# A change to a kernel

A Trainium2 kernel in raw Bass. Each change is traced through the code before it is run; then its result is given, and at the end why.

## The inputs

From the reference program:

~~~python
kernel_name = 'mk_adaln_ffn_d2_seqx_r4_e2e80c'
~~~

The reference program's inputs, by name, type and shape:

~~~text
x: float32 [32, 64, 1024]
cond_512: float32 [32, 128]
L0_cond_weights: float32 [4, 64, 64, 3]
L0_cond_biases: float32 [4, 64]
L0_cond_mod_w: float32 [4, 64, 128]
L0_cond_mod_b: float32 [4, 64]
L0_ffn_A: float32 [64, 16, 1024]
L0_ffn_B: float32 [64, 1024, 16]
L0_ffn_Wr: float32 [64, 1024]
L1_cond_weights: float32 [4, 64, 64, 3]
L1_cond_biases: float32 [4, 64]
L1_cond_mod_w: float32 [4, 64, 128]
L1_cond_mod_b: float32 [4, 64]
L1_ffn_qweight: int32 [128, 1024]
L1_ffn_scales: float32 [1024, 1]
L1_ffn_zeros: float32 [1024, 1]
L1_ffn_bias: float32 [1024]
~~~

## The kernel

This version passes the check below. Parts that the changes do not touch are left out, as marked.

~~~python
from contextlib import ExitStack
import numpy as np
import concourse.bass as bass
import concourse.mybir as mybir
F32 = mybir.dt.float32
F32R = mybir.dt.float32r
I32 = mybir.dt.int32
ALU = mybir.AluOpType
ACT = mybir.ActivationFunctionType
AX = mybir.AxisListType
class Buffers:
    pass
B, C, D = 32, 64, 1024
STYLE = 128
P = 128
NPAIR = B // 2
H = D // 2
# ... lines 18 to 23 stand in the diff
SCALE = 1.0 / float(np.sqrt(C * TAPS ** 2))
# ... lines 25 to 27 left out
AHEAD = 3
SLOTS = 3
FIRST, END = NPAIR, 2 * NPAIR
def program(nc, t):
    with ExitStack() as outer:
        def sem(name):
            return outer.enter_context(nc.semaphore(name))
        def tensor(stack, name, shape, dt):
            return stack.enter_context(nc.sbuf_tensor(name, shape, dt))
        conv_ps = [outer.enter_context(nc.psum_tensor(f"conv_ps{i}", [P, 512], F32)) for i in range(2)]
        fold_ps = [outer.enter_context(nc.psum_tensor(f"fold_ps{i}", [P, 512], F32)) for i in range(2)]
        prod_ps = [outer.enter_context(nc.psum_tensor(f"prod_ps{i}", [P, 512], F32)) for i in range(2)]
        turn_ps = [outer.enter_context(nc.psum_tensor(f"turn_ps{i}", [P, 512], F32)) for i in range(2)]
        ident = tensor(outer, "ident", [P, P], F32)
        spread = tensor(outer, "spread", [P, 3, C], F32)
# ... lines 43 to 47 left out
        style_tab = tensor(outer, "style_tab", [P, LAYERS, B], F32)
# ... lines 49 to 51 left out
        x_in = [tensor(outer, f"x_in{a}", [P, H + 1], F32) for a in range(2)]
        x_scratch = nc.dram_tensor("x_after_first", [NPAIR, P, D], F32, kind="Internal").ap()
        S = Buffers()
        S.link = sem("link")
        S.edges_clear = sem("edges_clear")
        S.edges_loaded = sem("edges_loaded")
        S.ident_ready = sem("ident_ready")
        S.eps_ready = sem("eps_ready")
        S.pool_link = sem("pool_link")
        S.style_loaded, S.taps_loaded, S.cols_loaded = sem("style_loaded"), sem("taps_loaded"), sem("cols_loaded")
        S.w1_loaded, S.f3_loaded, S.w2_loaded = sem("w1_loaded"), sem("f3_loaded"), sem("w2_loaded")
        S.down_loaded, S.up_loaded, S.turn_loaded = sem("down_loaded"), sem("up_loaded"), sem("turn_loaded")
        S.down_blurred, S.up_blurred, S.turn_blurred = sem("down_blurred"), sem("up_blurred"), sem("turn_blurred")
        S.hi = {g: sem(f"hi_{g}") for g in ("w1", "f3", "f2", "turn", "w2", "down")}
# ... lines 66 to 75 stand in the diff
        S.inner_ready = sem("inner_ready")
        S.root_ready = sem("root_ready")
        S.bias4_ready = sem("bias4_ready")
        S.edge_ready = sem("edge_ready")
        S.edge_done = sem("edge_done")
        S.edges_done = sem("edges_done")
        S.fold3_done = sem("fold3_done")
        S.fold_in_hi = sem("fold_in_hi")
        S.fold_in_ready = sem("fold_in_ready")
        S.fold3_ready = sem("fold3_ready")
        S.fold2_done = sem("fold2_done")
# ... lines 87 to 94 stand in the diff
        S.fold2_hi = sem("fold2_hi")
        S.xin_loaded0 = sem("xin_loaded0")
        S.xin_loaded1 = sem("xin_loaded1")
        S.layer1_done = sem("layer1_done")
        S.xin_hi = sem("xin_hi")
        S.xin_split = sem("xin_split")
        S.cond_ready = sem("cond_ready")
        S.layer1_scaled = sem("layer1_scaled")
        S.layer1_hi = sem("layer1_hi")
        S.layer1_ready = sem("layer1_ready")
# ... lines 105 to 111 stand in the diff
        S.gated_turned = sem("gated_turned")
        S.hgt_ready = sem("hgt_ready")
        S.out_done = sem("out_done")
        S.top_max = sem("top_max")
        S.exp_ready = sem("exp_ready")
        S.hgt_hi = sem("hgt_hi")
        S.tail = sem("tail")
        S.res_loaded = sem("res_loaded")
        S.slot_loaded = [sem(f"slot_loaded{k}") for k in range(SLOTS)]
        S.rowsum_done = sem("rowsum_done")
# ... lines 122 to 128 stand in the diff
        S.ident_clear = sem("ident_clear")
        S.spread_ready = sem("spread_ready")
        S.y_stored = sem("y_stored")
        S.last_stored = sem("last_stored")
        S.quant_ready = sem("quant_ready")
        S.nibble_ready = sem("nibble_ready")
        S.b_hi_ready = sem("b_hi_ready")
        S.b_lo_ready = sem("b_lo_ready")
        S.a_loaded = [sem(f"a_loaded{k}") for k in range(KT)]
        S.b_loaded = [sem(f"b_loaded{k}") for k in range(KT)]
# ... lines 139 to 142 left out
        def link(v, ins):
            link_count[0] += 1
            ins.then_inc(S.link, 1)
            v.wait_ge(S.link, link_count[0])
# ... lines 147 to 157 left out
        def setup_inputs(stack, L, s):
            T = lambda n, s: tensor(stack, f"L{L}_{n}", s, F32)
# ... lines 160 to 165 stand in the diff
            T = lambda n, s: tensor(stack, f"L{L}_{n}", s, F32)
# ... lines 167 to 170 left out
        def setup_down(stack, L, s):
            T = lambda n, s: tensor(stack, f"L{L}_{n}", s, F32)
            s.down_three = T("down_three", [P, 4, C])
            s.down_raw, s.down_sum = T("down_raw", [P, 4, C]), T("down_sum", [P, 2, C])
        def setup_up(stack, L, s):
            T = lambda n, s: tensor(stack, f"L{L}_{n}", s, F32)
# ... lines 177 to 242 left out
        def tile_hi(L, s, group):
            hi, _, raw = tile_group(s, group)
            scale = SCALE if group in ("w1", "f3", "w2") else 1.0
            nc.scalar.activation(hi, raw, ACT.Identity, scale=scale).then_inc(S.hi[group], 1)
        def raw_lo(v, L, s, group):
            hi, lo, raw = tile_group(s, group)
            v.wait_ge(S.hi[group], L + 1)
            nc.vector.scalar_tensor_tensor(out=lo, in0=raw, scalar=SCALE, in1=hi.bitcast(F32), op0=ALU.mult, op1=ALU.subtract).then_inc(S.lo[group], 1)
# ... lines 251 to 254 left out
        def act_down(act, L, s):
            act.wait_ge(S.down_blurred, L + 1)
            nc.scalar.activation(down_T[:, :, :], s.down[:, 1:4, :], ACT.Identity).then_inc(S.down_ready, 1)
        def act_root(act, L, s):
            act.wait_ge(S.squares_done, L + 1)
            if L == 0:
                act.wait_ge(S.eps_ready, 1)
            nc.scalar.activation(s.root[:, :], tables_ps[L][:, 256:256 + LAYERS * B], ACT.Sqrt, bias=eps_col[:, 0:1],
                                 scale=SCALE * SCALE).then_inc(S.root_ready, 1)
# ... lines 264 to 304 left out
# ... lines 305 to 313 stand in the diff
            v.wait_ge(S.style_done, L + 1)
            v.wait_ge(S.cols_loaded, 16 * (L + 1))
# ... lines 316 to 321 stand in the diff
# ... lines 322 to 420 left out
        def at(tab, c, a, bufs):
            n = 2 * c + a - bufs.first_sample
            return tab[:, n:n + 1] if isinstance(n, int) else tab[:, bass.ds(n, 1)]
# ... lines 424 to 440 left out
        def act_fold_start(act, c, bufs, first=False):
# ... lines 442 to 454 left out
        def pe_fold3(pe, c, bufs, first=False):
# ... lines 456 to 469 left out
        def act_fold3(act, c, bufs, first=False):
            act.wait_ge(S.fold3_done, c + 1)
            if not first or bufs.first_sample:
                act.wait_ge(S.fold2_done, c)
            if first and bufs.first_sample:
                act.wait_ge(S.lo["f2"], 2)
            act.nop(nofuse=True)
            for a in range(2):
                nc.scalar.activation(bufs.r_hi[:, :, a, :], fold3_out(a), ACT.Identity, scale=at(scale2, c, a, bufs)).then_inc(S.fold3_hi, 1)
        def dve_fold3(v, c, bufs):
            v.wait_ge(S.fold3_hi, 2 * c + 2)
            for a in range(2):
                nc.vector.scalar_tensor_tensor(out=bufs.r_lo[:, :, a, :], in0=fold3_out(a), scalar=at(scale2, c, a, bufs),
                                               in1=bufs.r_hi[:, :, a, :].bitcast(F32), op0=ALU.mult, op1=ALU.subtract).then_inc(S.fold3_ready, 1)
        FOLD2 = [(0, 0, 0), (2, 0, 1), (4, 0, 2), (1, 1, 1), (3, 1, 2)]
        def pe_fold2(pe, c, bufs, first=False):
# ... lines 486 to 497 left out
        def act_fold2(act, c, bufs, first=False):
# ... lines 499 to 508 left out
        def dve_fold2(v, c, bufs):
# ... lines 510 to 514 left out
# ... lines 515 to 527 stand in the diff
        def pe_layer1(pe, c, a, bufs, first=False):
            pe.wait_ge(S.xin_split, 2 * c + a + 1)
            if first:
                pe.wait_ge(S.lo["w1"], bufs.first_sample // B + 1)
            if not first or bufs.first_sample:
                pe.wait_ge(S.cond_out, 2 * c + a - 1)
            cut = lambda w: (lambda i: w[a][:, i:i + H])
            products(conv_ps[a][:, :], (0, 1), tiles(w1_hi), tiles(w1_lo), cut(bufs.x_hi), cut(bufs.x_lo)).then_inc(S.layer1_done, 1)
        def act_layer1(act, c, a, bufs):
            act.wait_ge(S.layer1_done, 2 * c + a + 1)
            act.nop(nofuse=True)
            ps, hi = conv_ps[a], bufs.h_hi[a]
            nc.scalar.activation(ps[:, :], ps[:, :], ACT.Identity, bias=at(bias1, c, a, bufs), scale=at(scale1, c, a, bufs)).then_inc(S.layer1_scaled, 1)
            act.wait_ge(S.layer1_scaled, 2 * c + a + 1)
            nc.scalar.activation(hi[0:C, 1:H + 1], ps[0:C, :], ACT.Identity)
            nc.scalar.activation(hi[C:P, 2:H + 2], ps[C:P, :], ACT.Identity).then_inc(S.layer1_hi, 1)
        def dve_layer1(v, c, a, bufs):
            v.wait_ge(S.layer1_hi, 2 * c + a + 1)
            low(bufs.h_lo[a][0:C, 1:H + 1], conv_ps[a][0:C, :], bufs.h_hi[a][0:C, 1:H + 1])
            low(bufs.h_lo[a][C:P, 2:H + 2], conv_ps[a][C:P, :], bufs.h_hi[a][C:P, 2:H + 2]).then_inc(S.layer1_ready, 1)
# ... lines 548 to 572 left out
        def pe_turn(pe, f, bufs, packed):
            for a in range(2):
                pe.wait_ge(S.cond_ready, 2 * f + a + 1)
                for j in range(4):
                    cols = slice(j, H, 4) if packed else slice(j * P, (j + 1) * P)
                    last = nc.tensor.transpose(turn_ps[a][:, j * P:(j + 1) * P], bufs.cond[:, a, cols], ident[:, :])
                last.then_inc(S.turned, 1)
        def act_turn(act, f, bufs):
            for a in range(2):
                act.wait_ge(S.turned, 2 * f + a + 1)
                nc.scalar.activation(bufs.xt_hi[:, :, a * C:(a + 1) * C], turn_ps[a][:, :].rearrange("p (k o) -> p k o", k=KT),
                                     ACT.Identity).then_inc(S.xt_hi, 1)
        def dve_turn(v, f, bufs):
            for a in range(2):
# ... lines 587 to 621 stand in the diff
        def pe_adapter_out(pe, f, bufs, n, first=False):
            pe.wait_ge(S.hgt_ready, 2 * f + 2)
            cols = slice(n * 512, (n + 1) * 512)
# ... lines 625 to 640 left out
        def dve_route(v, f, bufs):
            V = nc.vector
            n = [0]
            def step(ins):
                n[0] += 1
# ... lines 646 to 653 stand in the diff
            step(V.max(bufs.top[:, 8:16], bufs.rest[:, :]))
# ... lines 655 to 658 left out
            step(V.tensor_reduce(bufs.norm[:, 0:1], bufs.gate[:, :], AX.X, ALU.add))
# ... lines 660 to 669 stand in the diff
                low(bufs.xt_lo[:, 4 * n:4 * n + 4, :], turn_ps[n][:, :].rearrange("p (k o) -> p k o", k=4),
                    bufs.xt_hi[:, 4 * n:4 * n + 4, :]).then_inc(S.hgt_ready, 1)
        def dve_first_residual(v, f, bufs):
            v.wait_ge(S.res_loaded, 16 * (f + 1))
            for n in range(2):
                cols = slice(n * 512, (n + 1) * 512)
# ... lines 676 to 678 left out
        def pe_rowsum(pe, f, bufs, ps):
            pe.wait_ge(S.sums_reduced, f - NPAIR + 1)
            for a in range(2):
                to_rows = spread[:, 1 - a:3 - a, :].rearrange("p t o -> p (t o)")
                last = nc.tensor.matmul(ps[:, 0:1], to_rows, bufs.sums[:, a:a + 1], start=(a == 0), stop=(a == 1))
            last.then_inc(S.rowsum_done, 1)
# ... lines 685 to 694 stand in the diff
                last = nc.tensor.matmul(prod_ps[n][:, :], bufs.xt_lo[:, k, :], bufs.quant[:, k, cols], start=False, stop=(k == KT - 1))
            last.then_inc(S.out_done, 1)
        def dve_rowsum(v, f, bufs, ps):
            v.wait_ge(S.rowsum_done, f - NPAIR + 1)
            nc.vector.tensor_scalar(bufs.neg_sum[:, :], ps[:, 0:1], -1.0, None, ALU.mult).then_inc(S.rowsum_read, 1)
        def dve_second_residual(v, f, bufs, last=False):
# ... lines 701 to 713 left out
            if not last:
                v.wait_ge(S.x1_ready, 2 * f + 3)
                nc.vector.tensor_tensor(bufs.res[:, :], bufs.res[:, :], bufs.scaled[:, :], ALU.add).then_inc(S.y_ready, 1)
        set0, set1 = Buffers(), Buffers()
        conv = Buffers()
        conv_buffers(conv)
# ... lines 720 to 730 stand in the diff
        buf0.neg_max, buf0.norm = T0("neg_max", [P, 1]), T0("norm", [P, 3])
        buf0.cond = T0("cond0", [P, 2, H])
# ... lines 733 to 736 left out
        buf0.b_hi = T0("b_hi", [P, KT, D], F32R)
        with ExitStack() as stage:
            setup_inputs(stage, 0, set0)
# ... lines 740 to 746 stand in the diff
        buf0.xt, buf0.res = T0("xt0", [P, KT, 2, P], F32R), T0("res0", [P, D])
# ... lines 748 to 754 stand in the diff
        buf1 = [level_buffers(conv, 1) for _ in range(SLOTS)]
# ... lines 756 to 759 left out
        with ExitStack() as stage:
            setup_turn(stage, 1, set1)
# ... lines 762 to 771 stand in the diff
        def act_chunks(act, first, end, loaded, raw, hi, ready):
            for k in range(first, end):
                act.wait_ge(loaded[k], 16)
                nc.scalar.activation(hi[:, k, :], raw[:, k, :], ACT.Identity).then_inc(ready, 1)
# ... lines 776 to 787 left out
        def dve_nibbles(v, first, end):
            for k in range(first, end):
                if k >= 2:
                    v.wait_ge(S.quant_ready, k - 1)
                nc.vector.tensor_scalar(nibble[k % 2][:, :], packed[:, :], 4 * k, 15, ALU.logical_shift_right, ALU.bitwise_and).then_inc(S.nibble_ready, 1)
# ... lines 793 to 796 left out
        def sp_load(sp, c, first):
            src = x_pairs if first else x_scratch
            for a in range(2):
                rows = src[c if first else c - NPAIR, a * C:(a + 1) * C, :]
# ... lines 801 to 805 left out
        def _(sp):
            first_loads(sp, 0, set0)
            sp.dma_start(set0.cols[:, :], t["L0_cols"]).then_inc(S.cols_loaded, 16)
            sp_load(sp, 0, True)
# ... lines 810 to 816 stand in the diff
# ... lines 817 to 819 left out
# ... lines 820 to 826 stand in the diff
            sp.dma_start(set1.f3_raw[:, :], t["L1_f3"]).then_inc(S.f3_loaded, 16)
            sp.dma_start(set1.cols[:, :], t["L1_cols"]).then_inc(S.cols_loaded, 16)
# ... lines 829 to 836 left out
# ... lines 837 to 843 stand in the diff
# ... lines 844 to 860 left out
        def _(pool):
# ... lines 862 to 876 left out
# ... lines 877 to 884 stand in the diff
# ... lines 885 to 892 left out
# ... lines 893 to 899 stand in the diff
            for group in ("turn", "down"):
                blurred_lo(pool, 1, set1, group)
            pool.wait_ge(S.x1_ready, 2 * NPAIR + 1)
# ... lines 903 to 910 left out
            def store_output(f, slot):
                pool.wait_ge(S.y_ready, f - NPAIR + 1)
                pool.dma_start(out_pairs[f - NPAIR], buf1[slot].res[:, :]).then_inc(S.y_stored, 16)
# ... lines 914 to 919 stand in the diff
                    f = SLOTS * n + (FIRST + j)
# ... lines 921 to 933 left out
        def _(pe):
# ... lines 935 to 950 left out
            def first_step(i, first, conv=buf0):
                c = i + 1
                second = conv is not buf0
                pe_layer1(pe, c, 0, conv, second)
# ... lines 955 to 963 stand in the diff
                pe_cond(pe, c, 0, conv)
                pe_gated_turn(pe, i, buf0)
# ... lines 966 to 972 stand in the diff
# ... lines 973 to 975 left out
# ... lines 976 to 982 stand in the diff
                pe_adapter_out(pe, f, buf0, n)
            slot = lambda f: buf1[f % SLOTS]
# ... lines 985 to 991 stand in the diff
# ... lines 992 to 999 left out
# ... lines 1000 to 1018 stand in the diff
            pe.wait_ge(S.quant_ready, KT)
# ... lines 1020 to 1024 left out
            def second_step(i, bufs):
                c = i + AHEAD
                pe_layer1(pe, c, 0, bufs)
                pe.wait_ge(S.rowsum_read, i - NPAIR + 1)
                pe_turn(pe, i, bufs, True)
                pe_layer1(pe, c, 1, bufs)
                pe_fold3(pe, c, bufs)
                pe_quant(pe, i, 0, bufs)
                pe_fold2(pe, c, bufs)
                pe_quant(pe, i, 1, bufs)
                pe_rowsum(pe, i, bufs, turn_ps[0])
                pe_cond(pe, c, 0, bufs)
                pe_cond(pe, c, 1, bufs)
            with pe.Fori(0, (END - FIRST - 1 - AHEAD) // SLOTS) as n:
                for j in range(SLOTS):
                    second_step(SLOTS * n + (FIRST + 1 + j), buf1[(FIRST + 1 + j) % SLOTS])
# ... lines 1041 to 1070 stand in the diff
                act.wait_ge(S.w2_loaded, 16 * (L + 1))
                tile_hi(L, s, "w2")
                tile_hi(L, s, "down")
# ... lines 1074 to 1091 stand in the diff
            act_ends(act, 0, 0, buf0)
# ... lines 1093 to 1096 left out
            def first_step(i, first, conv=buf0):
# ... lines 1098 to 1100 left out
                if first:
                    act_a(act, 7, KT)
# ... lines 1103 to 1109 stand in the diff
                act_fold2(act, c, conv)
                if first:
                    act_b(act, 3, KT)
            def first_pair(i, first=False):
# ... lines 1114 to 1116 left out
                act_gated_turn(act, i, buf0)
# ... lines 1118 to 1123 stand in the diff
            f, c = NPAIR - 2, NPAIR - 1
# ... lines 1125 to 1127 left out
            tile_hi(1, set1, "w1")
            act.wait_ge(S.f3_loaded, 32)
            tile_hi(1, set1, "f3")
            act_gated_turn(act, f, buf0)
# ... lines 1132 to 1137 stand in the diff
            tile_hi(1, set1, "f2")
# ... lines 1139 to 1146 left out
            act.wait_ge(S.bias4_ready, 2)
# ... lines 1148 to 1153 stand in the diff
            act_fold2(act, c, slot(c))
            act_fold_start(act, c + 1, slot(c + 1))
            act_nibbles(act, 4, 6)
# ... lines 1157 to 1203 stand in the diff
            dve_pads(v, conv)
# ... lines 1205 to 1239 left out
            def first_pair(i, first=False):
                c = i + 1
# ... lines 1242 to 1248 stand in the diff
                split(c + 1, buf0)
# ... lines 1250 to 1255 left out
            dve_fold_start(v, c, buf0)
# ... lines 1257 to 1263 stand in the diff
# ... lines 1264 to 1270 left out
# ... lines 1271 to 1277 stand in the diff
            split(c, slot(c))
# ... lines 1279 to 1284 left out
# ... lines 1285 to 1317 stand in the diff
                dve_second_residual(v, i, bufs)
            second_step(FIRST, slot(FIRST), True)
            loops = (END - FIRST - 1 - AHEAD) // SLOTS
# ... lines 1321 to 1323 left out
            for j in range(SLOTS):
# ... lines 1325 to 1340 stand in the diff
# ... lines 1341 to 1343 left out
def level_arrays(cond, w, biases, mod_w, mod_b):
# ... lines 1345 to 1347 left out
    cols = np.concatenate([twice(mod_b).T, twice(biases).T], axis=1)
# ... lines 1349 to 1360 left out
def lay_out(inputs):
# ... lines 1362 to 1368 left out
    for L in range(2):
# ... lines 1370 to 1377 stand in the diff
# ... lines 1378 to 1394 left out
~~~

## The check

Each version is built for the chip and then run in the instruction-level simulator with its race detector on. The run must end, and the outputs must be finite and agree with the reference within bounds. A version can fail by a data race, a semaphore race, a deadlock, NaN or inf, wrong values, a read of memory that it has not written, or a refusal by the build. The simulator fills memory that was never written with NaN and refuses most reads of bytes that still belong to an earlier tile.

## Change 1, to the kernel above

~~~diff
--- before.py
+++ after.py
@@ -18,6 +18,7 @@
 DOWN_PAIRS, R_PAIRS, E_PAIRS = 3, 4, 4
 NE, RANK = 64, 16
 KR = NE * RANK
+GROUPS = ((0, 384), (384, 768), (768, NE + KR))
 KT = D // P
 TAPS = 3
 LAYERS = 4
@@ -66,10 +67,11 @@
         S.lo = {g: sem(f"lo_{g}") for g in ("w1", "f3", "f2", "turn", "w2", "down")}
         S.down_ready = sem("down_ready")
         S.scale3_ready = sem("scale3_ready")
-        S.router_hi, S.router_lo = sem("router_hi"), sem("router_lo")
         S.a_hi_ready, S.a_lo_ready = sem("a_hi_ready"), sem("a_lo_ready")
         S.style_done = sem("style_done")
         S.style_sq_ready = sem("style_sq_ready")
+        S.style_tab_ready = sem("style_tab_ready")
+        S.pads_ready = sem("pads_ready")
         S.squares_done = sem("squares_done")
         S.tables_ready = sem("tables_ready")
         S.inner_done = sem("inner_done")
@@ -87,8 +89,6 @@
         S.fold3_hi = sem("fold3_hi")
         S.fold2_ready = sem("fold2_ready")
         S.fold2_lo = sem("fold2_lo")
-        S.partial_scores = sem("partial_scores")
-        S.parts_copied = sem("parts_copied")
         S.sums_reduced = sem("sums_reduced")
         S.cond_done = sem("cond_done")
         S.cond_out = sem("cond_out")
@@ -105,7 +105,6 @@
         S.turned = sem("turned")
         S.xt_hi = sem("xt_hi")
         S.xt_ready = sem("xt_ready")
-        S.scored = sem("scored")
         S.x1_ready = sem("x1_ready")
         S.hidden_done = sem("hidden_done")
         S.gated = sem("gated")
@@ -122,7 +121,6 @@
         S.rowsum_read = sem("rowsum_read")
         S.biased = sem("biased")
         S.y_ready = sem("y_ready")
-        S.router_loaded = sem("router_loaded")
         S.x1_stored = sem("x1_stored")
         S.quant_loaded = sem("quant_loaded")
         S.consts_loaded = sem("consts_loaded")
@@ -160,6 +158,7 @@
             s.level = L
             s.head, s.taps = T("head", [STYLE, B + LAYERS * 2 * C]), T("taps", [C, LAYERS, C, TAPS])
             s.w1_raw, s.f3_raw = [T(n, [P, 2 * P]) for n in ("w1_raw", "f3_raw")]
+            s.squares = s.taps if L else T("squares", [C, LAYERS, C, TAPS])
             s.style_T = s.head[:, 0:B]
             s.mod_wT = s.head[:, B:].rearrange("k (l m) -> k l m", l=LAYERS)
         def setup_kept(stack, L, s):
@@ -305,9 +304,13 @@
         def sums_vector(v, L, s):
             V = nc.vector
             v.wait_ge(S.taps_loaded, 16 * (L + 1))
-            link(v, V.tensor_reduce(s.wsum_T[:, LAYERS:, 0, :], s.taps[:, 2:4, :, :], AX.X, ALU.add))
-            link(v, V.tensor_tensor(s.taps[:, :, :, :], s.taps[:, :, :, :], s.taps[:, :, :, :], ALU.mult))
-            link(v, V.tensor_reduce(s.wsum_T[:, 0:LAYERS, 0, :], s.taps[:, :, :, :], AX.X, ALU.add))
+            if L:
+                link(v, V.tensor_reduce(s.wsum_T[:, LAYERS:, 0, :], s.taps[:, 2:4, :, :], AX.X, ALU.add))
+            link(v, V.tensor_tensor(s.squares[:, :, :, :], s.taps[:, :, :, :], s.taps[:, :, :, :], ALU.mult))
+            last = V.tensor_reduce(s.wsum_T[:, 0:LAYERS, 0, :], s.squares[:, :, :, :], AX.X, ALU.add)
+            if not L:
+                last = V.tensor_reduce(s.wsum_T[:, LAYERS:, 0, :], s.taps[:, 2:4, :, :], AX.X, ALU.add)
+            link(v, last)
             V.tensor_copy(s.wsum_T[:, :, 1, :], s.wsum_T[:, :, 0, :])
         def style_vector(v, L, s):
             V = nc.vector
@@ -316,6 +319,7 @@
             for l in range(LAYERS):
                 last = V.tensor_scalar(style_tab[:, l, :], tables_ps[L][:, 64 + l * B:64 + (l + 1) * B], mod_b(s, l), None, ALU.add)
             link(v, last)
+            v.sem_inc(S.style_tab_ready, 1)
             V.tensor_tensor(s.style_sq[:, :, :], style_tab[:, :, :], style_tab[:, :, :], ALU.mult).then_inc(S.style_sq_ready, 1)
         def tables_vector(v, L, s):
             n = L + 1
@@ -515,13 +519,20 @@
             v.wait_ge(S.fold2_lo, c + 1)
             nc.vector.tensor_copy(flat(lo[0:C, :, :, C:P]), flat(lo[C:P, :, :, 0:C]).bitcast(F32))
             nc.vector.tensor_copy(flat(lo[C:P, 0:E_PAIRS - 1, :, C:P]), flat(lo[0:C, 1:E_PAIRS, :, 0:C]).bitcast(F32)).then_inc(S.fold2_ready, 1)
+        def act_split(act, c, a, bufs, first=False):
+            act.wait_ge((S.xin_loaded0, S.xin_loaded1)[a], 32 * (c + 1))
+            if first:
+                act.wait_ge(S.style_tab_ready, bufs.first_sample // B + 1)
+            if not first or bufs.first_sample:
+                act.wait_ge(S.layer1_done, 2 * c + a - 1)
+            act.nop(nofuse=True)
+            nc.scalar.activation(bufs.x_hi[a][:, :], x_in[a][:, :], ACT.Identity, scale=at(style_tab[:, 0, :], c, a, bufs)).then_inc(S.xin_hi, 1)
         def dve_split(v, c, a, bufs, first=False):
             v.wait_ge((S.xin_loaded0, S.xin_loaded1)[a], 32 * (c + 1))
             if not first or bufs.first_sample:
                 v.wait_ge(S.layer1_done, 2 * c + a - 1)
             src = x_in[a][:, :]
             sc = at(style_tab[:, 0, :], c, a, bufs)
-            nc.vector.tensor_scalar(bufs.x_hi[a][:, :], src, sc, None, ALU.mult).then_inc(S.xin_hi, 1)
             v.wait_ge(S.xin_hi, 2 * c + a + 1)
             nc.vector.scalar_tensor_tensor(out=bufs.x_lo[a][:, :], in0=src, scalar=sc, in1=bufs.x_hi[a][:, :].bitcast(F32),
                                            op0=ALU.mult, op1=ALU.subtract).then_inc(S.xin_split, 1)
@@ -587,35 +598,23 @@
                 v.wait_ge(S.xt_hi, 2 * f + a + 1)
                 low(bufs.xt_lo[:, :, a * C:(a + 1) * C], turn_ps[a][:, :].rearrange("p (k o) -> p k o", k=KT),
                     bufs.xt_hi[:, :, a * C:(a + 1) * C]).then_inc(S.xt_ready, 1)
-        def pe_scores(pe, f, bufs, first=False):
-            pe.wait_ge(S.xt_ready, 2 * f + 2)
-            if first:
-                pe.wait_ge(S.router_lo, 1)
-            for k in range(KT):
-                last = nc.tensor.matmul(turn_ps[0][:, 0:2 * P], bufs.wr[:, k, :], bufs.xt[:, k, :, :], start=(k == 0), stop=(k == KT - 1))
-            last.then_inc(S.partial_scores, 1)
-        def act_scores(act, f, bufs):
-            act.wait_ge(S.partial_scores, f + 1)
-            act.wait_ge(S.scored, f + 1)
-            nc.scalar.activation(bufs.score_parts[:, :], turn_ps[0][:, 0:2 * P], ACT.Identity).then_inc(S.parts_copied, 1)
-        def pe_score_sum(pe, f, bufs):
-            pe.wait_ge(S.parts_copied, f + 1)
-            nc.tensor.matmul(turn_ps[1][:, 0:NE], bufs.score_parts[:, 0:P], spread[:, 1, :], start=True, stop=False)
-            nc.tensor.matmul(turn_ps[1][:, 0:NE], bufs.score_parts[0:NE, P:2 * P], spread[0:NE, 1, :], start=False, stop=True).then_inc(S.scored, 1)
+        hidden_ps = (prod_ps[0], prod_ps[1], turn_ps[1])
         def pe_hidden(pe, f, n, bufs, first=False):
             if n == 0:
+                pe.wait_ge(S.xt_ready, 2 * f + 2)
                 pe.wait_ge(S.x1_ready, 2 * f + 1)
-            cols = slice(n * 512, (n + 1) * 512)
+            cols = slice(*GROUPS[n])
+            out = hidden_ps[n][:, 0:cols.stop - cols.start]
             for k in range(KT):
                 if first and n == 0:
                     pe.wait_ge(S.a_lo_ready, k + 1)
-                nc.tensor.matmul(prod_ps[n][:, :], bufs.xt_hi[:, k, :], bufs.a_hi[:, k, cols], start=(k == 0), stop=False)
-                nc.tensor.matmul(prod_ps[n][:, :], bufs.xt_hi[:, k, :], bufs.a_lo[:, k, cols], start=False, stop=False)
-                last = nc.tensor.matmul(prod_ps[n][:, :], bufs.xt_lo[:, k, :], bufs.a_hi[:, k, cols], start=False, stop=(k == KT - 1))
+                nc.tensor.matmul(out, bufs.xt_hi[:, k, :], bufs.a_hi[:, k, cols], start=(k == 0), stop=False)
+                nc.tensor.matmul(out, bufs.xt_hi[:, k, :], bufs.a_lo[:, k, cols], start=False, stop=False)
+                last = nc.tensor.matmul(out, bufs.xt_lo[:, k, :], bufs.a_hi[:, k, cols], start=False, stop=(k == KT - 1))
             last.then_inc(S.hidden_done, 1)
         def pe_gated_turn(pe, f, bufs):
             for n in range(2):
-                pe.wait_ge(S.gated, 2 * f + n + 1)
+                pe.wait_ge(S.gated, 3 * f + n + 2)
                 for j in range(4):
                     last = nc.tensor.transpose(turn_ps[n][:, j * P:(j + 1) * P], bufs.gated[:, n * 512 + j * P:n * 512 + (j + 1) * P], ident[:, :])
                 last.then_inc(S.gated_turned, 1)
@@ -646,8 +645,8 @@
                 ins.then_inc(S.tail, 1)
                 v.wait_ge(S.tail, TOP_STEPS * f + n[0])
                 v.nop(nofuse=True)
-            v.wait_ge(S.scored, f + 2)
-            step(V.tensor_copy(bufs.scores[:, :], turn_ps[1][:, 0:NE]))
+            v.wait_ge(S.hidden_done, 3 * f + 1)
+            step(V.tensor_copy(bufs.scores[:, :], hidden_ps[0][:, 0:NE]))
             step(V.max(bufs.top[:, 0:8], bufs.scores[:, :]))
             V.tensor_scalar(bufs.neg_max[:, :], bufs.top[:, 0:1], -1.0, None, ALU.mult).then_inc(S.top_max, 1)
             step(V.match_replace(bufs.rest[:, :], bufs.top[:, 0:8], bufs.scores[:, :], LOWEST))
@@ -660,10 +659,12 @@
             step(V.reciprocal(bufs.norm[:, 1:2], bufs.norm[:, 0:1]))
             V.tensor_scalar(bufs.norm[:, 2:3], bufs.norm[:, 1:2], LORA_SCALE, None, ALU.mult)
         def dve_gate(v, f, n, bufs):
-            v.wait_ge(S.hidden_done, 2 * f + n + 1)
+            v.wait_ge(S.hidden_done, 3 * f + n + 1)
             by_rank = lambda ap: ap.rearrange("p (r k) -> p r k", k=NE)
-            nc.vector.tensor_tensor(by_rank(bufs.gated[:, n * 512:(n + 1) * 512]), by_rank(prod_ps[n][:, :]),
-                                    bufs.gate[:, :].unsqueeze(1).broadcast_to([P, RANK // 2, NE]), ALU.mult).then_inc(S.gated, 1)
+            first, end = max(GROUPS[n][0], NE), GROUPS[n][1]
+            shift = GROUPS[n][0]
+            nc.vector.tensor_tensor(by_rank(bufs.gated[:, first - NE:end - NE]), by_rank(hidden_ps[n][:, first - shift:end - shift]),
+                                    bufs.gate[:, :].unsqueeze(1).broadcast_to([P, (end - first) // NE, NE]), ALU.mult).then_inc(S.gated, 1)
         def dve_gated_turn(v, f, bufs):
             for n in range(2):
                 v.wait_ge(S.hgt_hi, 2 * f + n + 1)
@@ -685,10 +686,11 @@
         def dve_reduce(v, f, bufs):
             v.wait_ge(S.cond_ready, 2 * f + 2)
             nc.vector.tensor_reduce(bufs.sums[:, :], bufs.cond[:, :, :], AX.X, ALU.add).then_inc(S.sums_reduced, 1)
-        def pe_quant(pe, f, n, bufs):
+        def pe_quant(pe, f, n, bufs, apart=False):
             if n == 0:
                 pe.wait_ge(S.xt_ready, 2 * f + 2)
-            pe.wait_ge(S.x1_ready, 2 * f + n)
+            if n == 0 or apart:
+                pe.wait_ge(S.x1_ready, 2 * f + (n if apart else 1))
             cols = slice(n * 512, (n + 1) * 512)
             for k in range(KT):
                 nc.tensor.matmul(prod_ps[n][:, :], bufs.xt_hi[:, k, :], bufs.quant[:, k, cols], start=(k == 0), stop=False)
@@ -720,11 +722,10 @@
         level0 = ExitStack()
         buf0 = level_buffers(conv, 0)
         T0 = lambda n, s, d=F32: tensor(level0, n, s, d)
-        buf0.wr = T0("wr", [P, KT, 2 * NE], F32R)
-        buf0.a_hi = T0("a_hi", [P, KT, KR], F32R)
+        buf0.a_hi = T0("a_hi", [P, KT, NE + KR], F32R)
         with ExitStack() as stage:
-            a_raw = tensor(stage, "a_raw", [P, KT, KR], F32)
-        buf0.a_lo = T0("a_lo", [P, KT, KR], F32R)
+            a_raw = tensor(stage, "a_raw", [P, KT, NE + KR], F32)
+        buf0.a_lo = T0("a_lo", [P, KT, NE + KR], F32R)
         buf0.scores, buf0.rest, buf0.rest2 = T0("scores", [P, NE]), T0("rest", [P, NE]), T0("rest2", [P, NE])
         buf0.chosen = buf0.rest
         buf0.gate_exp, buf0.gate, buf0.top = T0("gate_exp", [P, NE]), T0("gate", [P, NE]), T0("top", [P, 2 * 8])
@@ -740,7 +741,6 @@
             setup_down(stage, 0, set0)
             setup_up(stage, 0, set0)
             setup_turn(stage, 0, set0)
-            wr_raw = tensor(stage, "wr_raw", [P, KT, NE], F32)
         with ExitStack() as stage:
             b_raw = tensor(stage, "b_raw", [P, KT, D], F32)
         buf0.b_lo = T0("b_lo", [P, KT, D], F32R)
@@ -748,7 +748,7 @@
         buf0.xt_hi, buf0.xt_lo = buf0.xt[:, :, 0, :], buf0.xt[:, :, 1, :]
         setup_inputs(level0, 1, set1)
         setup_kept(level0, 1, set1)
-        buf0.gated, buf0.score_parts = buf0.cond[:, :, :].rearrange("p a h -> p (a h)"), buf0.cond[:, 0, 0:2 * P]
+        buf0.gated = buf0.cond[:, :, :].rearrange("p a h -> p (a h)")
         level0.close()
         level1 = ExitStack()
         T1 = lambda n, s, d=F32: tensor(level1, n, s, d)
@@ -762,10 +762,11 @@
         nibble = [T1(f"nibble{i}", [P, D], I32) for i in range(2)]
         quant = T1("quant", [P, KT, D], F32R)
         buf1[0].cond = T1("cond10", [P, 2, H])
-        sums, neg_sum, scaled = T1("sums", [P, 2]), T1("neg_sum", [P, 1]), T1("scaled", [P, D])
+        scaled = T1("scaled", [P, D])
         scales, zeros, bias = T1("scales", [P, D]), T1("zeros", [P, D]), T1("bias", [P, D])
         for n, b in enumerate(buf1):
-            b.quant, b.sums, b.neg_sum, b.scaled, b.scales, b.zeros, b.bias = quant, sums, neg_sum, scaled, scales, zeros, bias
+            b.quant, b.scaled, b.scales, b.zeros, b.bias = quant, scaled, scales, zeros, bias
+            b.sums, b.neg_sum = T1(f"sums{n}", [P, 2]), T1(f"neg_sum{n}", [P, 1])
             b.res = T1(f"res1{n}", [P, D])
             b.xt_hi, b.xt_lo = T1(f"xt_hi1{n}", [P, KT, P], F32R), T1(f"xt_lo1{n}", [P, KT, P], F32R)
         level1.close()
@@ -810,7 +811,6 @@
             fold_loads(sp, 0, set0)
             sp.dma_start(set0.x_edge[:, :, :, :], t["x_edge"]).then_inc(S.edges_loaded, 16)
             edge_weight_loads(sp, 0, set0)
-            sp.dma_start(wr_raw[:, :, :], t["router"]).then_inc(S.router_loaded, 16)
             for k in range(KT):
                 sp.dma_start(a_raw[:, k, :], t["adapter_in"][:, k, :]).then_inc(S.a_loaded[k], 16)
             sp.wait_ge(S.xin_split, 2)
@@ -820,7 +820,6 @@
             sp.wait_ge(S.down_ready, 1)
             for group in ("w1", "f3", "f2", "turn", "w2", "down"):
                 sp.wait_ge(S.lo[group], 1)
-            sp.wait_ge(S.router_lo, 1)
             for k in range(KT):
                 sp.dma_start(b_raw[:, k, :], t["adapter_out"][:, k, :]).then_inc(S.b_loaded[k], 16)
             first_loads(sp, 1, set1)
@@ -837,7 +836,7 @@
             sp.dma_start(set1.up[:, 1:5, :], t["L1_up"]).then_inc(S.up_loaded, 16)
             sp.wait_ge(S.xin_split, 2 * NPAIR + 2)
             sp_load(sp, NPAIR + 1, False)
-            sp.wait_ge(S.hidden_done, 2 * NPAIR)
+            sp.wait_ge(S.hidden_done, 3 * NPAIR)
             sp.dma_start(set1.turn_raw[:, 3:8, :], t["L1_turn"]).then_inc(S.turn_loaded, 16)
             sp.dma_start(packed[:, :], t["L1_ffn_qweight"]).then_inc(S.quant_loaded, 16)
             sp.dma_start(set1.w2_raw[:, :], t["L1_w2"]).then_inc(S.w2_loaded, 16)
@@ -877,8 +876,6 @@
             blur_turn(pool, 0, set0)
             for group in ("f2", "turn", "down"):
                 blurred_lo(pool, 0, set0, group)
-            pool.wait_ge(S.router_hi, 1)
-            nc.gpsimd.tensor_tensor(buf0.wr[:, :, NE:2 * NE], wr_raw[:, :, :], buf0.wr[:, :, 0:NE].bitcast(F32), ALU.subtract).then_inc(S.router_lo, 1)
             pool.dma_start(buf0.res[:, :], x_pairs[0]).then_inc(S.res_loaded, 16)
             def next_residual(i):
                 pool.wait_ge(S.x1_ready, 2 * i + 3)
@@ -893,7 +890,7 @@
             blur_up(pool, 1, set1)
             blurred_lo(pool, 1, set1, "f2")
             next_residual(NPAIR - 2)
-            pool.wait_ge(S.hidden_done, 2 * NPAIR)
+            pool.wait_ge(S.hidden_done, 3 * NPAIR)
             nc.gpsimd.memset(set1.x_edge[:, :, :, :], 0.0).then_inc(S.edges_clear, 1)
             turn_pads(pool, set1)
             blur_turn(pool, 1, set1)
@@ -914,6 +911,7 @@
             for f in range(FIRST, FIRST + SLOTS):
                 load_residual(f, f % SLOTS)
             pool.wait_ge(S.consts_loaded, 16 * 3)
+            pool.wait_ge(S.edges_done, 2)
             add_bias(FIRST % SLOTS, 1)
             with pool.Fori(0, (END - FIRST - 1 - AHEAD) // SLOTS) as n:
                 for j in range(SLOTS):
@@ -955,9 +953,7 @@
                 pe_turn(pe, i, buf0, False)
                 pe_layer1(pe, c, 1, conv)
                 pe_fold3(pe, c, conv, second)
-                pe_scores(pe, i, buf0, first)
                 pe_hidden(pe, i, 0, buf0, first)
-                pe_score_sum(pe, i, buf0)
                 pe_fold2(pe, c, conv, second)
             def first_products(i, first=False, conv=buf0):
                 c = i + 1
@@ -966,7 +962,8 @@
                 pe_cond(pe, c, 1, conv)
             def first_pair(i, first):
                 first_step(i, first)
-                pe_hidden(pe, i, 1, buf0)
+                for n in (1, 2):
+                    pe_hidden(pe, i, n, buf0)
                 first_products(i)
                 for n in range(2):
                     pe_adapter_out(pe, i, buf0, n, first)
@@ -976,7 +973,8 @@
             f = NPAIR - 2
             first_step(f, False)
             style_tensor(pe, 1, set1)
-            pe_hidden(pe, f, 1, buf0)
+            for n in (1, 2):
+                pe_hidden(pe, f, n, buf0)
             first_products(f)
             squares_tensor(pe, 1, set1)
             for n in range(2):
@@ -985,7 +983,8 @@
             f, c = NPAIR - 1, NPAIR
             first_step(f, False, slot(c))
             inner_tensor(pe, 1, set1, 0)
-            pe_hidden(pe, f, 1, buf0)
+            for n in (1, 2):
+                pe_hidden(pe, f, n, buf0)
             inner_tensor(pe, 1, set1, 1)
             first_products(f, conv=slot(c))
             pe.wait_ge(S.bias4_ready, 2)
@@ -1000,19 +999,19 @@
             for a in range(2):
                 pe_cond(pe, c, a, slot(c))
             c = NPAIR + 2
+            pe.wait_ge(S.x1_ready, 2 * NPAIR + 1)
+            edge_tensor(pe, 1, set1, 0)
             pe_fold2(pe, c, slot(c))
             pe_layer1(pe, c, 0, slot(c))
-            pe.wait_ge(S.x1_ready, 2 * NPAIR + 1)
-            edge_tensor(pe, 1, set1, 0)
             pe_layer1(pe, c, 1, slot(c))
+            edge_tensor(pe, 1, set1, 1)
             pe_cond(pe, c, 0, slot(c))
             pe_cond(pe, c, 1, slot(c))
-            edge_tensor(pe, 1, set1, 1)
+            edge_tensor(pe, 1, set1, 2)
             i, c = NPAIR, NPAIR + AHEAD
-            for a in range(2):
-                pe_layer1(pe, c, a, slot(c))
-            edge_tensor(pe, 1, set1, 2)
+            pe_layer1(pe, c, 0, slot(c))
             pe_fold3(pe, c, slot(c))
+            pe_layer1(pe, c, 1, slot(c))
             edge_tensor(pe, 1, set1, 3)
             pe_turn(pe, i, slot(i), True)
             pe_fold2(pe, c, slot(c))
@@ -1041,30 +1040,22 @@
             f = END - AHEAD
             pe.wait_ge(S.rowsum_read, f - NPAIR + 1)
             pe_turn(pe, f, slot(f), True)
-            pe_quant(pe, f, 0, slot(f))
+            pe.wait_ge(S.cond_out, 2 * END - 1)
+            pe_rowsum(pe, f, slot(f), conv_ps[0])
+            pe_quant(pe, f, 0, slot(f), True)
             pe_turn(pe, f + 1, slot(f + 1), True)
-            pe_quant(pe, f, 1, slot(f))
-            pe_rowsum(pe, f, slot(f), conv_ps[0])
-            pe_quant(pe, f + 1, 0, slot(f + 1))
+            pe_quant(pe, f, 1, slot(f), True)
+            pe.wait_ge(S.cond_out, 2 * END)
+            pe_rowsum(pe, f + 1, slot(f + 1), conv_ps[1])
+            pe_quant(pe, f + 1, 0, slot(f + 1), True)
             pe_turn(pe, f + 2, slot(f + 2), True)
-            pe_quant(pe, f + 1, 1, slot(f + 1))
+            pe_quant(pe, f + 1, 1, slot(f + 1), True)
             pe.wait_ge(S.rowsum_read, f - NPAIR + 2)
-            pe_rowsum(pe, f + 1, slot(f + 1), conv_ps[0])
-            pe_quant(pe, f + 2, 0, slot(f + 2))
-            pe.wait_ge(S.rowsum_read, f - NPAIR + 3)
             pe_rowsum(pe, f + 2, slot(f + 2), conv_ps[0])
-            pe_quant(pe, f + 2, 1, slot(f + 2))
+            pe_quant(pe, f + 2, 0, slot(f + 2), True)
+            pe_quant(pe, f + 2, 1, slot(f + 2), True)
         @block.scalar
         def _(act):
-            def tiles_and_root(L, s):
-                act.wait_ge(S.w1_loaded, 16 * (L + 1))
-                tile_hi(L, s, "w1")
-                act.wait_ge(S.f3_loaded, 16 * (L + 1))
-                tile_hi(L, s, "f3")
-                act_root(act, L, s)
-                act_down(act, L, s)
-                act.wait_ge(S.up_blurred, L + 1)
-                tile_hi(L, s, "f2")
             def edge_tiles(L, s):
                 act.wait_ge(S.turn_blurred, L + 1)
                 tile_hi(L, s, "turn")
@@ -1074,18 +1065,29 @@
             def ready(L):
                 act.wait_ge(S.bias4_ready, L + 1)
                 act.wait_ge(S.edges_done, L + 1)
+            def split(c, bufs, first=False):
+                for a in range(2):
+                    act_split(act, c, a, bufs, first)
             nc.scalar.preload_act_table(ACT.Sqrt)
-            tiles_and_root(0, set0)
+            act.wait_ge(S.w1_loaded, 16)
+            tile_hi(0, set0, "w1")
+            act.wait_ge(S.pads_ready, 1)
+            split(0, buf0, True)
+            act.wait_ge(S.f3_loaded, 16)
+            tile_hi(0, set0, "f3")
+            act_root(act, 0, set0)
+            act_down(act, 0, set0)
+            act.wait_ge(S.up_blurred, 1)
+            tile_hi(0, set0, "f2")
             act_fold_start(act, 0, buf0, True)
             edge_tiles(0, set0)
             act.wait_ge(S.tables_ready, 1)
             act_layer1(act, 0, 0, buf0)
             act_fold3(act, 0, buf0, True)
             act_layer1(act, 0, 1, buf0)
-            act.wait_ge(S.router_loaded, 16)
-            nc.scalar.activation(buf0.wr[:, :, 0:NE], wr_raw[:, :, :], ACT.Identity).then_inc(S.router_hi, 1)
             act_a(act, 0, 1)
             act_fold2(act, 0, buf0, True)
+            split(1, buf0)
             act_a(act, 1, 5)
             ready(0)
             act_cond(act, 0, 0, buf0)
@@ -1103,7 +1105,6 @@
                 act_layer1(act, c, 0, conv)
                 act_fold3(act, c, conv, second)
                 act_layer1(act, c, 1, conv)
-                act_scores(act, i, buf0)
                 if first:
                     act_b(act, 0, 3)
                 act_exp(act, i, buf0)
@@ -1118,6 +1119,7 @@
                 for a in range(2):
                     act_cond(act, c, a, buf0)
                     act_ends(act, c, a, buf0)
+                split(c + 1, buf0)
             first_pair(0, True)
             with act.Fori(1, NPAIR - 2) as i:
                 first_pair(i)
@@ -1132,6 +1134,7 @@
             for a in range(2):
                 act_cond(act, c, a, buf0)
                 act_ends(act, c, a, buf0)
+            split(NPAIR, buf1[NPAIR % SLOTS], True)
             act_root(act, 1, set1)
             act_down(act, 1, set1)
             act.wait_ge(S.up_blurred, 2)
@@ -1148,6 +1151,7 @@
             for a in range(2):
                 act_cond(act, c, a, slot(c))
             c = NPAIR + 1
+            split(c, slot(c))
             act_fold3(act, c, slot(c))
             edge_tiles(1, set1)
             act_nibbles(act, 0, 4)
@@ -1157,47 +1161,61 @@
             for a in range(2):
                 act_layer1(act, c, a, slot(c))
             act_fold3(act, c + 1, slot(c + 1))
+            split(c + 1, slot(c + 1))
             act.wait_ge(S.x1_ready, 2 * NPAIR + 1)
             act_nibbles(act, 6, KT)
             for a in range(2):
                 act_cond(act, c, a, slot(c))
             c = NPAIR + 2
             act_fold2(act, c, slot(c))
+            for a in range(2):
+                act_layer1(act, c, a, slot(c))
             act_fold_start(act, c + 1, slot(c + 1))
-            for a in range(2):
-                act_layer1(act, c, a, slot(c))
+            split(c + 1, slot(c + 1))
             for a in range(2):
                 act_cond(act, c, a, slot(c))
+            c = NPAIR + AHEAD
+            act_layer1(act, c, 0, slot(c))
+            act_fold3(act, c, slot(c))
+            act_layer1(act, c, 1, slot(c))
             act.wait_ge(S.edges_done, 2)
             for f in range(NPAIR, NPAIR + AHEAD):
                 for a in range(2):
                     act_ends(act, f, a, slot(f))
-            def second_step(i, bufs, opening=False):
+                if f == NPAIR:
+                    act_turn(act, f, slot(f))
+            def second_step(i, bufs, opening=False, last=False):
                 c = i + AHEAD
                 if not opening:
                     act_fold_start(act, c, bufs)
-                act_turn(act, i, bufs)
-                act_layer1(act, c, 0, bufs)
-                act_fold3(act, c, bufs)
-                act_layer1(act, c, 1, bufs)
+                    act_turn(act, i, bufs)
+                    act_layer1(act, c, 0, bufs)
+                    act_fold3(act, c, bufs)
+                    act_layer1(act, c, 1, bufs)
                 act_fold2(act, c, bufs)
+                if not last:
+                    split(c + 1, bufs)
                 for a in range(2):
                     act_cond(act, c, a, bufs)
                     act_ends(act, c, a, bufs)
             second_step(FIRST, slot(FIRST), True)
-            with act.Fori(0, (END - FIRST - 1 - AHEAD) // SLOTS) as n:
+            loops = (END - FIRST - 1 - AHEAD) // SLOTS
+            with act.Fori(0, loops - 1) as n:
                 for j in range(SLOTS):
                     second_step(SLOTS * n + (FIRST + 1 + j), buf1[(FIRST + 1 + j) % SLOTS])
+            for j in range(SLOTS):
+                f = FIRST + 1 + SLOTS * (loops - 1) + j
+                second_step(f, slot(f), last=(j == SLOTS - 1))
             for f in range(END - AHEAD, END):
                 act_turn(act, f, slot(f))
         @block.vector
         def _(v):
             v.sem_inc(S.x1_ready, 1)
             v.sem_inc(S.rowsum_read, 1)
-            v.sem_inc(S.scored, 1)
             for a in range(2):
                 nc.vector.memset(x_in[a][0:C, H:H + 1], 0.0)
-                nc.vector.memset(x_in[a][C:P, 0:1], 0.0)
+                pads = nc.vector.memset(x_in[a][C:P, 0:1], 0.0)
+            pads.then_inc(S.pads_ready, 1)
             def split(c, bufs, first=False):
                 for a in range(2):
                     dve_split(v, c, a, bufs, first)
@@ -1242,7 +1260,8 @@
                 dve_fold_start(v, c, buf0)
                 first_step(i, first)
                 first_gates(i, first)
-                dve_gate(v, i, 1, buf0)
+                for n in (1, 2):
+                    dve_gate(v, i, n, buf0)
                 if first:
                     dve_b(v, 4, KT)
                 dve_gated_turn(v, i, buf0)
@@ -1257,7 +1276,8 @@
             first_step(f)
             sums_vector(v, 1, set1)
             first_gates(f)
-            dve_gate(v, f, 1, buf0)
+            for n in (1, 2):
+                dve_gate(v, f, n, buf0)
             style_vector(v, 1, set1)
             raw_lo(v, 1, set1, "w1")
             raw_lo(v, 1, set1, "f3")
@@ -1271,7 +1291,8 @@
             first_gates(f, conv=slot(c))
             inner_vector(v, 1, set1, 0)
             dve_fold_start(v, c + 1, slot(c + 1))
-            dve_gate(v, f, 1, buf0)
+            for n in (1, 2):
+                dve_gate(v, f, n, buf0)
             inner_vector(v, 1, set1, 1)
             dve_gated_turn(v, f, buf0)
             c = NPAIR + 1
@@ -1285,33 +1306,41 @@
             dve_fold_start(v, c + 1, slot(c + 1))
             dve_nibbles(v, 4, 6)
             dve_first_residual(v, f, buf0)
+            dve_nibbles(v, 6, KT)
             for a in range(2):
                 dve_layer1(v, c, a, slot(c))
             c = NPAIR + 2
             dve_fold3(v, c, slot(c))
+            raw_lo(v, 1, set1, "w2")
+            edge_vector(v, 1, set1, 0)
             split(c, slot(c))
-            raw_lo(v, 1, set1, "w2")
-            dve_nibbles(v, 6, KT)
-            edge_vector(v, 1, set1, 0)
             dve_fold2(v, c, slot(c))
+            edge_vector(v, 1, set1, 1)
+            for a in range(2):
+                dve_layer1(v, c, a, slot(c))
             dve_fold_start(v, c + 1, slot(c + 1))
-            for a in range(2):
-                dve_layer1(v, c, a, slot(c))
-            edge_vector(v, 1, set1, 1)
-            split(c + 1, slot(c + 1))
-            for step in (2, 3, 4):
-                edge_vector(v, 1, set1, step)
+            edge_vector(v, 1, set1, 2)
+            c = NPAIR + AHEAD
+            split(c, slot(c))
+            edge_vector(v, 1, set1, 3)
+            dve_layer1(v, c, 0, slot(c))
+            dve_fold3(v, c, slot(c))
+            edge_vector(v, 1, set1, 4)
+            dve_layer1(v, c, 1, slot(c))
             v.wait_ge(S.consts_loaded, 16 * 3)
             def second_step(i, bufs, opening=False, last=False):
                 c = i + AHEAD
                 if not opening:
                     dve_fold_start(v, c, bufs)
                 dve_turn(v, i, bufs)
-                dve_layer1(v, c, 0, bufs)
-                dve_fold3(v, c, bufs)
-                dve_layer1(v, c, 1, bufs)
-                dve_reduce(v, i, bufs)
+                if not opening:
+                    dve_layer1(v, c, 0, bufs)
+                    dve_fold3(v, c, bufs)
+                    dve_layer1(v, c, 1, bufs)
+                    dve_reduce(v, i, bufs)
                 dve_fold2(v, c, bufs)
+                if opening:
+                    dve_reduce(v, i, bufs)
                 if not last:
                     split(c + 1, bufs)
                 dve_rowsum(v, i, bufs, turn_ps[0])
@@ -1325,16 +1354,15 @@
                 f = FIRST + 1 + SLOTS * (loops - 1) + j
                 second_step(f, slot(f), last=(j == SLOTS - 1))
             f = END - AHEAD
+            for g in range(f, END):
+                dve_reduce(v, g, slot(g))
             dve_turn(v, f, slot(f))
-            dve_reduce(v, f, slot(f))
+            dve_rowsum(v, f, slot(f), conv_ps[0])
             dve_turn(v, f + 1, slot(f + 1))
-            dve_rowsum(v, f, slot(f), conv_ps[0])
             dve_second_residual(v, f, slot(f))
-            dve_reduce(v, f + 1, slot(f + 1))
+            dve_rowsum(v, f + 1, slot(f + 1), conv_ps[1])
             dve_turn(v, f + 2, slot(f + 2))
-            dve_rowsum(v, f + 1, slot(f + 1), conv_ps[0])
             dve_second_residual(v, f + 1, slot(f + 1))
-            dve_reduce(v, f + 2, slot(f + 2))
             dve_rowsum(v, f + 2, slot(f + 2), conv_ps[0])
             dve_second_residual(v, f + 2, slot(f + 2), last=True)
 def polyphase(a):
@@ -1370,8 +1398,7 @@
         g = [a[f"L{L}_cond_{n}"] for n in ("weights", "biases", "mod_w", "mod_b")]
         out.update({f"L{L}_{n}": v for n, v in level_arrays(a["cond_512"], *g).items()})
     rows = lambda m: m.reshape(m.shape[0], KT // 2, P, 2).transpose(2, 1, 3, 0).reshape(P, KT, m.shape[0])
-    out["adapter_in"] = rows(a["L0_ffn_A"].transpose(1, 0, 2).reshape(KR, D))
-    out["router"] = rows(a["L0_ffn_Wr"])
+    out["adapter_in"] = np.concatenate([rows(a["L0_ffn_Wr"]), rows(a["L0_ffn_A"].transpose(1, 0, 2).reshape(KR, D))], axis=2)
     b = polyphase(a["L0_ffn_B"].transpose(0, 2, 1))
     out["adapter_out"] = b.reshape(NE, KT, 2, D).transpose(2, 0, 1, 3).reshape(P, KT, D)
     out["L1_ffn_qweight"] = polyphase(a["L1_ffn_qweight"])
~~~

### Trace

**Step 1. Hunks in order.**
- `GROUPS` splits 1088 adapter columns into 384, 384 and 320.
- Router and score semaphores go; `style_tab_ready` and `pads_ready` come.
- `squares` is new for level 0. `sums_vector` is reordered, and `style_vector` gains a `sem_inc`.
- `act_split` writes `x_hi` on ScalarE. `dve_split` keeps only `x_lo`.
- Score functions go. `hidden_ps` is prod_ps[0], prod_ps[1], turn_ps[1]. The route and gate counts become 3 per pair.
- `pe_quant` gains `apart`.
- Storage: `wr`, `wr_raw` and `score_parts` go; `a_hi`, `a_lo`, `a_raw` widen; `sums` and `neg_sum` become per slot.
- SP and Pool lose their router waits, and use `3 * NPAIR`. Pool waits `edges_done` 2 before `add_bias`.
- PE, ScalarE and VectorE orders change in the pairs, the transition, the opening and the tail. `adapter_in` gets the router in front.

**Step 2. Sums and style.** Level 0 squares into `s.squares`, so the later reduce still sees raw taps. Level 1 reduces first, then squares in place. At level 0 only the last reduce is linked; VectorE's queue is strict FIFO, and the copy follows `link(v, last)`. `style_tab_ready` is raised by a sequencer `sem_inc`, which would be no completion signal by itself, but it follows the wait inside `link`, on the last of the four writes.

**Step 3. Can ScalarE read unready inputs in the split?** It waits `pads_ready` 1, `xin_loaded` 32(c+1) and, when first, `first_sample // B + 1`. By the `at` indexing the level 1 base is 32, giving 2. For overwriting `x_hi` at c it waits `layer1_done` 2c+a-1, which is layer 1 of c-1 on side a. That product waited `xin_split`, so VectorE's read of the old `x_hi` is also finished. SP refills `x_in` behind `xin_split`, which follows `xin_hi`, so both readers are covered.

**Step 4. Does level 1's `style_tab` write race with ScalarE?** The last level 0 split is for c = 15, issued at i = 13 on both engines. VectorE's `v.wait_ge(S.xin_hi, 2 * c + a + 1)` there precedes `style_vector(v, 1, set1)` at f = 14. Ordered.

**Step 5. Hidden groups.** Widths 384, 384 and 320 each fit one 512-column bank. Gate slices: n=0 takes columns 64..384 into gated 0..320, five ranks; n=1 takes 0..384 of its bank into 320..704, six ranks; n=2 takes 0..320 into 704..1024, five ranks. All 1024 are written. The turn of 0..512 needs groups 0 and 1: `3f + n + 2` gives 3f+2. The second turn needs 3f+3, which also frees turn_ps[1] before it is transposed into.

**Step 6. Banks around hidden.** Group 2 writes turn_ps[1]; its old readers ended by `xt_ready` 2f+2, waited at n=0. Both prod banks are free by `x1_ready` 2f+1. Routing reads prod_ps[0] after `hidden_done` 3f+1 while PE works in another bank. The transposed gate reuses `xt_hi`, but ScalarE waits `gated_turned`, and those transposes follow all three groups on PE, whose matmuls complete in program order. `gated` aliases `cond`; PE's turn of `cond` ends before hidden, and `act_gated_turn` precedes `act_cond`.

**Step 7. Router data.** `a_raw` is loaded per k over all 1088 columns, matching the concatenation on axis 2. `a_lo_ready` k+1 covers both parts. Scores get the three hi/lo products and `TOP_STEPS` still counts the copy.

**Step 8. Space and overlays.** Removed `wr` is 8·128·4 = 4096 bytes; `a_hi` and `a_lo` each gain 2048, so the sum is unchanged. The stage gains 3072 and loses 2048 bytes; its total cannot be formed. Does `b_raw` hit live `squares`? SP waits `down_ready` 1, raised after `act_root`, which waited `squares_done`. Dropping `router_hi` lets Pool load `res` earlier; it is still issued after its own blurs and `lo` work. Which staged buffer could lie under `res` is in left-out lines, so nothing printed shows an overlap. Level 1 writes over the adapter area wait `hidden_done` 48, or follow hidden in PE order.

**Step 9. Startup deadlock?** ScalarE now waits for `style_tab` before `act_root`. The printed `style_vector` needs `style_done` and `cols_loaded` only; neither needs the root. `split(1)` waits `layer1_done` 1 and 2, both reached by then, and the load behind `xin_split` 2. The VectorE start order is left out.

**Step 10. Transition cycle?** N is 16.
- PE: edge0, fold2(18), layer1(18), edge1, cond(18), edge2, layer1(19,0), fold3(19), layer1(19,1), edge3, turn(16), fold2(19).
- VectorE: fold3(18), w2 lo, e0, split(18), fold2(18), e1, layer1(18), fold_start(19), e2, split(19), e3, layer1(19,0), fold3(19), e4, layer1(19,1).
- ScalarE: split(18), last nibbles, cond(17), fold2(18), layer1(18), fold_start(19), split(19), cond(18), layer1(19,0), fold3(19), layer1(19,1), then `edges_done` 2.

e4 needs edge3, which follows the layer1(19,1) products, fed by split(19). No cycle. Nibbles 6 and 7 wait `quant_ready` 5 and 6, given by `act_nibbles(4, 6)`. `x1_ready` 33 precedes them on VectorE.

**Step 11. Opening and loops.** ScalarE does ends(16), then turn(16), after layer1 and fold3 of 19; PE turn(16) follows edge3. VectorE's opening skips exactly the work done earlier. `loops` is 12 // 3 = 4: three trips cover i = 17..25, the unrolled part 26..28, and the last skips a split for c = 32. A middle step i = 20 splits 24 after layer1(23). Writing cond for c = i+3 follows PE's rowsum(i), hence `sums_reduced`, so `dve_reduce(i)` is safe.

**Step 12. Quant and tail.** Normal n=0 waits 2f+1, covering both banks. Apart waits 2f, then 2f+1. In the tail f = 29: `cond_out` 63 frees conv_ps[0], and 64 frees conv_ps[1]. Hoisted reduces write distinct slots 2, 0, 1. rowsum(31) reuses conv_ps[0] after `rowsum_read` 15, which is 1 plus the fourteen reads through pair 29. turn(30) and turn(31) follow the earlier `xt_ready` waits. Residual 29 needs quant 29, which precedes anything waiting on it.

**Step 13. Weighing.** No fault was reached. The riskiest new access is ScalarE's cross-engine write of `x_hi` and read of `style_tab`; the `layer1_done` wait and VectorE's `xin_hi` wait close it. Residual doubt lies in the earlier `res` load and in unseen start-up and PSUM alias lines. The forecast is a pass.

Verdict before the run: it passes the check (chance of passing: 79 in 100).

### Result

The version passed the check. It also gave the right result on a Trainium2 chip.

## Why change 1 passed

A near version failed with a data race:

~~~text
PsumBankConflict: PSUM bank conflict (core 0): PE WRITE(conv_ps0) and the earlier Activation READ(conv_ps0) both use PSUM bank 0, partitions 0-31, and nothing orders them: the earlier instruction is Activation instruction #751 and engine PE is only synchronized with Activation instructions through #750.
Prior Instruction I-3457 : ACT Activation out=[dt.float32@cond11_set+1:[[1024, 128], [1, 510]]] in=[dt.float32@conv_ps0_set+1:[[512, 128], [1, 510]], dt.float32@bias4_set+30:[[32, 128], [1, 1]], dt.float32@demod_tab_set+126:[[128, 128], [1, 1]], 0] func=ActivationFunctionType.Identity  update:S[cond_out]++1
[cut]
~~~

From that version to this one:

~~~diff
--- before.py
+++ after.py
@@ -1041,8 +1041,10 @@
             pe.wait_ge(S.rowsum_read, f - NPAIR + 1)
             pe_turn(pe, f, slot(f), True)
+            pe.wait_ge(S.cond_out, 2 * END - 1)
             pe_rowsum(pe, f, slot(f), conv_ps[0])
             pe_quant(pe, f, 0, slot(f), True)
             pe_turn(pe, f + 1, slot(f + 1), True)
             pe_quant(pe, f, 1, slot(f), True)
+            pe.wait_ge(S.cond_out, 2 * END)
             pe_rowsum(pe, f + 1, slot(f + 1), conv_ps[1])
             pe_quant(pe, f + 1, 0, slot(f + 1), True)
~~~

The tail is where this could most easily break. `pe_rowsum(pe, f, slot(f), conv_ps[0])` moved ahead of the quant products. The hoisted `dve_reduce(v, g, slot(g))` needs only `cond_ready` 2g+2, so for pair 29 `sums_reduced` no longer says anything about ScalarE's cond work of pair 31.

With END = 32, `pe.wait_ge(S.cond_out, 2 * END - 1)` asks for 63, the increment of ScalarE's read of conv_ps[0] for c = 31, a = 0. The near version lacks that wait. Its message names exactly this pair: a PE write of conv_ps0 against an Activation read that updates `cond_out`. The bias offset +30 is 2·31 + 0 − 32.

In the kernel before the change, rowsum(29) stood after `pe_quant(pe, f, 0, slot(f))`. That waits `xt_ready` 60, fed by `act_turn`, which follows all cond work on ScalarE's FIFO queue.

The second wait, for 64, guards conv_ps[1]. It is likely redundant, since quant(29, 0) has waited `xt_ready` by then; removing it alone is not run.

The deciding rule comes from the message and the PSUM page: two engines must be ordered on one bank and quadrant.

The trace in hindsight. Step 12 decided it: "`cond_out` 63 frees conv_ps[0], and 64 frees conv_ps[1]", which recounts correctly, as does `rowsum_read` 15 (1 plus pairs 16 to 29). It did not say that the moved rowsum had lost the `xt_ready` protection, and step 13 ranked the `x_hi` split as riskier. Steps 8 and 9 rested partly on left-out lines. The pass settles in the checker, for this version, the doubts about the early `res` load, the start-up order and the PSUM aliases; the chip run shows a right result.

To carry over. When a PSUM write is moved ahead of other work on its engine, list the waits that work carried and check that one still covers the bank's last reader on the other engine.
